# Wider pipeline lag, and split-queue weight loads extended to every second chunk with an earlier issue point

A Trainium2 kernel in Tile, reviewed for correctness before it was run.

## The reference

~~~python
import numpy as np
import jax
import jax.numpy as jnp
def _softmax(x, axis=-1):
    return jax.nn.softmax(x, axis=axis)
def _gelu(x):
    return jax.nn.gelu(x, approximate=True)
def _silu(x):
    return jax.nn.silu(x)
def _sigmoid(x):
    return jax.nn.sigmoid(x)
def _layernorm(x, axis=-1, eps=1e-5):
    m = jnp.mean(x, axis=axis, keepdims=True)
    v = jnp.var(x, axis=axis, keepdims=True)
    return (x - m) / jnp.sqrt(v + eps)
def _scatter_add(tgt, idx, src, axis=0):
    return tgt.at[idx].add(src)
def _segment_sum(src, seg, n):
    return jax.ops.segment_sum(src, seg, n)
kernel_name = 'mk_rec_standalone_d1_rec_d1349f'
def setup_inputs(seed: int = 0):
    np.random.seed(seed)
    _w = jnp.asarray
    def _rec_inputs():
        import jax
        import jax.numpy as jnp
        _rk = jax.random.key(seed)
        r_inputs = 7.22013e-05 + 1.00017 * jax.random.normal(jax.random.fold_in(_rk, 1), (1024, 32, 128), jnp.float32)
        return r_inputs
    r_inputs = _rec_inputs()
    def _L0_rec_setup():
        import jax, jax.numpy as jnp
        import numpy as np
        import itertools
        FIELD_SIZE = 32
        EMBED_SIZE = 128
        _pairs = np.array(list(itertools.combinations(range(FIELD_SIZE), 2)), dtype=np.int32)
        I_IDX = jnp.asarray(_pairs[:, 0])
        J_IDX = jnp.asarray(_pairs[:, 1])
        key = jax.random.key(seed)
        k1, k2 = jax.random.split(key)
        B = 2048
        P = FIELD_SIZE * (FIELD_SIZE - 1) // 2
        inputs = jax.random.normal(k1, (B, FIELD_SIZE, EMBED_SIZE), dtype=jnp.float32)
        W = jax.random.normal(k2, (P, EMBED_SIZE, EMBED_SIZE), dtype=jnp.float32) * (1.0 / np.sqrt(EMBED_SIZE))
        return {'inputs': inputs, 'W': W}
    _L0_rec_all = _L0_rec_setup()
    _L0_rec_in = {k: v for k, v in _L0_rec_all.items() if k in ('W', )}
    del _L0_rec_all
    return {
        "r_inputs": r_inputs,
        "L0_rec_W": _L0_rec_in["W"],
    }
def reference(r_inputs, L0_rec_W):
    import jax
    import jax.numpy as jnp
    def _L0_rec_ref(inputs, W):
        import jax, jax.numpy as jnp
        import numpy as np
        import itertools
        FIELD_SIZE = 32
        EMBED_SIZE = 128
        _pairs = np.array(list(itertools.combinations(range(FIELD_SIZE), 2)), dtype=np.int32)
        I_IDX = jnp.asarray(_pairs[:, 0])
        J_IDX = jnp.asarray(_pairs[:, 1])
        v_i = inputs[:, I_IDX, :]
        v_j = inputs[:, J_IDX, :]
        transformed = jnp.einsum('bpd,ped->bpe', v_i, W)
        return transformed * v_j
    y = _L0_rec_ref(r_inputs, L0_rec_W)
    return y
~~~

## The kernel before

This version passed the check below.

~~~python
from contextlib import ExitStack
import concourse.bass as bass
import concourse.tile as tile
from concourse import mybir
from concourse._compat import with_exitstack
F32 = mybir.dt.float32
F32R = mybir.dt.float32r
ALU = mybir.AluOpType
P = 128
NF = 32
NQ = NF * (NF - 1) // 2
BT = 1024
HB = 512
WC = 2
WL = 8
OG = 4
EPS = 2.0**-12
NATIVE = 5
SHARED = 16
XDLAG = 10
LAG = 2
PB = 4
WB = 3
WLEAD = 12
XAFTER = 54
XLEAD = 5
XG = 4
NE = 14
ROWS = 8 * NE
WAPART = (45, 47, 49, 51, 54, 58, 60)
BACK = 3
XAT = (313, 219, 141, 52)
OWAIT = 20
SLAG = 2
PB = 4
def _pairs():
    return [(i, j) for i in range(NF - 2, -1, -1) for j in range(i + 1, NF)]
@with_exitstack
def kernel_body(
    ctx: ExitStack,
    tc: tile.TileContext,
    xt: bass.AP,
    wt: bass.AP,
    out: bass.AP,
):
    nc = tc.nc
    pairs = _pairs()
    nchunk = NQ // WC
    xpool = ctx.enter_context(tc.tile_pool(name="x", bufs=1))
    spool = ctx.enter_context(tc.tile_pool(name="xs", bufs=2))
    rpool = ctx.enter_context(tc.tile_pool(name="wr", bufs=WB))
    wpool = ctx.enter_context(tc.tile_pool(name="ws", bufs=4))
    opool = ctx.enter_context(tc.tile_pool(name="o", bufs=1))
    ppool = ctx.enter_context(tc.tile_pool(name="ps", bufs=PB, space=bass.MemoryType.PSUM))
    x_sb = {}
    def load_x(f, pieces=1, eng=None):
        if f == 0:
            t = rpool.tile([P, WL, P], F32, tag="w", name="x_0").rearrange("p q e -> p (q e)")
        else:
            t = xpool.tile([P, BT], F32, tag=f"x{f}", name=f"x_{f}")
        s = BT // pieces
        for k in range(pieces):
            (eng or nc.sync).dma_start(out=t[:, k * s : (k + 1) * s], in_=xt[f, :, k * s : (k + 1) * s])
        x_sb[f] = t
    w_raw = {}
    mark = xpool.tile([32, 16], F32, tag="mark", name="mark")
    def move_on(k):
        nc.gpsimd.dma_start(out=mark[: 2 * k], in_=xt[0, : 2 * k, :16].rearrange("(b a) n -> a b n", a=k))
    def load_apart(dst, src):
        nc.gpsimd.dma_start(out=dst[:ROWS], in_=src[:ROWS].rearrange("(b a) m n -> a b m n", a=NE))
        nc.sync.dma_start(out=dst[ROWS:], in_=src[ROWS:])
    def load_group(k):
        t = xpool.tile([P, XG, BT], F32, tag=f"g{k}", name=f"x_g{k}")
        f = XG * k + 1
        nc.sync.dma_start(out=t, in_=xt[f : f + XG].rearrange("m d b -> (m d b)").rearrange("(d m b) -> d m b", m=XG, b=BT))
        for m in range(XG):
            x_sb[f + m] = t[:, m, :]
    def load_w(c, splits=(0, WL), eng=nc.sync):
        w_raw[c] = rpool.tile([P, WL, P], F32, tag="w", name=f"w_{c}")
        if c in WAPART:
            load_apart(w_raw[c], wt[c])
            return
        for a, b in zip(splits, splits[1:]):
            eng.dma_start(out=w_raw[c][:, a:b, :], in_=wt[c, :, a:b, :])
    scaled, taken, halved = {}, {}, {}
    def apart(inst, other, reason="the halves of a pair lie in two banks"):
        if other is not None:
            tc.declare_no_dep(inst.ins, other.ins, reason=reason)
    w_s = {}
    def split_w(c, u):
        k = c * WC % WL
        raw = w_raw[c * WC // WL][:, k : k + WC, :].rearrange("p q e -> p (q e)")
        h, l, d = [wpool.tile([P, WC * P], F32R, tag=t, name=f"{t}_{c}") for t in ("wh", "wl", "wd")]
        halved[c] = nc.scalar.mul(h, raw, 1.0 - 2.0**-13)
        apart(halved[c], halved.get(c - 4), "one engine writes both, in order")
        nc.gpsimd.tensor_tensor(l, raw, h.bitcast(F32), ALU.subtract)
        nc.gpsimd.tensor_scalar(d, h.bitcast(F32), EPS, 1.0, ALU.mult, ALU.mult)
        nc.gpsimd.tensor_tensor(d, l.bitcast(F32), d.bitcast(F32), ALU.subtract)
        w_s[c] = (h, l, d)
    x_s = {}
    later = []
    def split_x(f, a, u):
        if a == 0:
            x_s[f] = [spool.tile([P, BT], F32R, tag=t, name=f"{t}_{f}") for t in ("xh", "xl", "xd")]
        s = slice(a, a + HB)
        h, l, d = [t[:, s] for t in x_s[f]]
        nc.scalar.mul(h, x_sb[f][:, s], 1.0 - 2.0**-13)
        nc.gpsimd.tensor_tensor(l, x_sb[f][:, s], h.bitcast(F32), ALU.subtract)
        nc.gpsimd.tensor_scalar(l, l.bitcast(F32), 1.0 / EPS, 1.0, ALU.mult, ALU.mult)
        if f > NF - 2 - NATIVE - SHARED:
            later.append((min(u + XDLAG, 2 * first_q[f] + LAG - 1), d, h.bitcast(F32), l.bitcast(F32)))
        else:
            nc.gpsimd.tensor_tensor(d, h.bitcast(F32), l.bitcast(F32), ALU.subtract)
    nq0 = NATIVE * (NATIVE + 1) // 2
    c0 = nq0 // WC
    first_q = {i: q for q, (i, j) in reversed(list(enumerate(pairs)))}
    todo = []
    for c in range(c0, nchunk):
        todo.append(((c - 3) * WC + 1, max(c * WC, nq0), lambda u, c=c: split_w(c, u)))
    for i in range(NF - 2 - NATIVE, -1, -1):
        for a in range(0, BT, HB):
            todo.append((first_q[i + 1] + 1 if i < NF - 3 - NATIVE else 2, first_q[i], lambda u, i=i, a=a: split_x(i, a, u)))
    todo.sort(key=lambda t: t[1])
    load_w(0, (0, 1, WL), nc.sync)
    load_x(NF - 2, pieces=2, eng=nc.scalar)
    load_x(NF - 1, pieces=2, eng=nc.scalar)
    load_x(NF - 3)
    load_x(NF - 4)
    load_w(1, eng=nc.sync)
    for f in range(NF - 5, NF - 4 - XLEAD, -1):
        load_x(f)
    load_w(2, eng=nc.sync)
    w_at = {}
    for c in range(WB, -(-NQ // WL)):
        free = (c - WB + 1) * WL if (c - WB) * WL < nq0 else 0
        early = 0 if XAFTER < c <= XAFTER + WB else WLEAD - 6
        w_at[max(c * WL - 3 * WC - 5 - early, free)] = c
    x_at = XAFTER * WL - 11
    assert x_at not in w_at and len(w_at) == NQ // WL - WB
    w_q = {c: q for q, c in w_at.items()}
    back = []
    ngroup = NF // XG // 2
    group_at = {q: k for k, q in enumerate(XAT)}
    assert all(q < first_q[XG * k + XG + 1] for q, k in group_at.items())
    until = {f"g{k}": q - OWAIT for q, k in group_at.items()}
    used = {t: n - 9 for n, t in enumerate(("s0", "s1", "s2", *sorted(until, reverse=True)))}
    def out_tile(g):
        t = min((t for t in used if (g + 1) * OG <= until.get(t, NQ + OG)), key=used.get)
        used[t] = g
        pool = xpool if t in until else opool
        return pool.tile([P, OG, BT], F32, tag=t, name=f"ot_{g}")
    ctx.enter_context(tc.manual_schedule())
    po, ots, stores = {}, {}, []
    def first(u):
        q, h = divmod(u, 2)
        i, c = pairs[q][0], q // WC
        r = slice(q % WC * P, (q % WC + 1) * P)
        s = slice(h * HB, (h + 1) * HB)
        if h == 0:
            po[q] = ppool.tile([P, BT], F32, tag="po", name=f"po_{q}")
        if q < nq0:
            nc.tensor.matmul(po[q][:, s], w_raw[q // WL][:, q % WL, :], x_sb[i][:, s], start=True, stop=True)
        else:
            for t in (0, 1):
                m = nc.tensor.matmul(po[q][:, s], w_s[c][t][:, r], x_s[i][t][:, s], start=t == 0, stop=t == 1)
                apart(m, scaled.get(u - 1) if h else None)
            scaled[u] = nc.scalar.mul(po[q][:, s], po[q][:, s], 1.0 + EPS)
            apart(scaled[u], taken.get(q - PB), "TensorE's products, which this waits for, have waited for it")
    def second(u):
        q, h = divmod(u, 2)
        i, j = pairs[q]
        r = slice(q % WC * P, (q % WC + 1) * P)
        s = slice(h * HB, (h + 1) * HB)
        if q >= nq0:
            m = nc.tensor.matmul(
                po[q][:, s], w_s[q // WC][2][:, r], x_s[i][2][:, s], start=False, stop=True, skip_group_check=True
            )
            apart(m, scaled[u ^ 1])
        g, k = divmod(q, OG)
        if k == 0 and h == 0:
            ots[g] = out_tile(g)
        if q >= NQ - 2:
            nc.vector.tensor_tensor(ots[g][:, k, s], po[q][:, s], x_sb[j][:, s], ALU.mult)
        elif h == 1:
            taken[q] = nc.vector.tensor_tensor(ots[g][:, k, :], po.pop(q), x_sb[j], ALU.mult)
        if q >= NQ - 2:
            stores.append((u + SLAG, out[g, :, k, s], ots[g][:, k, s]))
        elif g == 0 or q >= NQ - OG:
            if h == 1:
                stores.append((u + SLAG, out[g, :, k], ots[g][:, k]))
        elif k == OG - 1 and h == 1:
            stores.append((u + SLAG, out[g], ots[g]))
    for u in range(2 * NQ + LAG + SLAG):
        q = u // 2
        if u < 2 * NQ:
            i, j = pairs[q]
            if u % 2 == 0 and j == i + 1 and XG * ngroup < i - 2 - XLEAD:
                load_x(i - 2 - XLEAD)
            first(u)
            if u == 2 * nq0:
                move_on(5)
            if u % 2 == 0 and q in group_at:
                load_group(group_at[q])
            if u % 2 == 1 and q in w_at:
                load_w(w_at[q])
                if w_at[q] in WAPART:
                    back.append(q + BACK)
            if u % 2 == 0 and q in back:
                move_on(16 - NE if q < w_q[WAPART[-1]] else 13)
            if u == 2 * x_at + 1:
                load_x(0)
        if LAG <= u < 2 * NQ + LAG:
            second(u - LAG)
        while stores and stores[0][0] <= u - LAG:
            nc.scalar.dma_start(*stores.pop(0)[1:])
        if u % 2 == 1:
            ready = [t for t in todo if t[0] <= q]
            if ready:
                ready[0][2](u)
                todo.remove(ready[0])
        while later and later[0][0] <= u:
            nc.vector.tensor_tensor(*later.pop(0)[1:], ALU.subtract)
    assert not todo and not later and not stores
def kernel(**inputs):
    import numpy as _np
    import concourse.bacc as _bacc
    from concourse.bass_utils import run_bass_kernel_spmd as _run
    perm = _np.array([i * (2 * NF - 1 - i) // 2 + j - i - 1 for i, j in _pairs()])
    x = _np.asarray(inputs["r_inputs"])
    w = _np.asarray(inputs["L0_rec_W"])
    xt = _np.ascontiguousarray(x.transpose(1, 2, 0))
    for f in range(1, XG * 4, XG):
        xt[f : f + XG] = xt[f : f + XG].transpose(1, 0, 2).copy().reshape(XG, P, BT)
    wt = _np.ascontiguousarray(w[perm].reshape(NQ // WL, WL, P, P).transpose(0, 3, 1, 2))
    for c in WAPART:
        wt[c, :ROWS] = wt[c, :ROWS].reshape(NE, 8, WL, P).transpose(1, 0, 2, 3).reshape(ROWS, WL, P).copy()
    nc = _bacc.Bacc("TRN2", target_bir_lowering=False, num_devices=1, dynamic_dma_scratch_size=2048)
    arrays, args = {}, []
    for name, a in (("xt", xt), ("wt", wt)):
        arrays[f"in_{name}_dram"] = a
        args.append(nc.dram_tensor(f"in_{name}_dram", a.shape, mybir.dt.from_np(a.dtype), kind="ExternalInput").ap())
    args.append(nc.dram_tensor("out_0_dram", (-(-NQ // OG), P, OG, BT), F32, kind="ExternalOutput").ap())
    with tile.TileContext(nc) as tc:
        kernel_body(tc, *args)
    r = _run(nc, [arrays], core_ids=[0])
    got = r.results[0]["out_0_dram"]
    y = _np.empty((BT, NQ, P), _np.float32)
    y[:, perm, :] = got.transpose(3, 0, 2, 1).reshape(BT, -1, P)[:, :NQ]
    return y
~~~

## The change

The kernel computes all 496 field-pair products on one core. It emulates fp32 with split float32r matmuls and streams 62 weight chunks through three raw SBUF buffers that also host `x_0` for a while. The change routes every even weight chunk from 12 to 60 partly through the GpSimd DMA queue and issues those loads four pairs sooner, so that the slower path is hidden. It also moves the correction product and the evacuation one half-step later (`LAG = 3`), giving ScalarE's rescale more time before TensorE needs it.

~~~diff
--- before.py
+++ after.py
@@ -17,18 +17,19 @@
 EPS = 2.0**-12
 NATIVE = 5
 SHARED = 16
 XDLAG = 10
-LAG = 2
+LAG = 3
 PB = 4
 WB = 3
 WLEAD = 12
+WSOON = 4
 XAFTER = 54
 XLEAD = 5
 XG = 4
 NE = 14
 ROWS = 8 * NE
-WAPART = (45, 47, 49, 51, 54, 58, 60)
+WAPART = tuple(range(12, 62, 2))
 BACK = 3
 XAT = (313, 219, 141, 52)
 OWAIT = 20
 SLAG = 2
@@ -133,8 +134,10 @@
     w_at = {}
     for c in range(WB, -(-NQ // WL)):
         free = (c - WB + 1) * WL if (c - WB) * WL < nq0 else 0
         early = 0 if XAFTER < c <= XAFTER + WB else WLEAD - 6
+        if c in WAPART:
+            early += WSOON
         w_at[max(c * WL - 3 * WC - 5 - early, free)] = c
     x_at = XAFTER * WL - 11
     assert x_at not in w_at and len(w_at) == NQ // WL - WB
     w_q = {c: q for q, c in w_at.items()}
~~~

## The check

The check is the build for the chip, then a run in the instruction-level simulator with its race detector on. The run must end, and the outputs must be finite and agree with the reference within bounds. The ways it can end:

A. it passes
B. a data race: two accesses to the same memory (SBUF, PSUM or DRAM) that nothing orders, a PSUM bank conflict among them
C. a semaphore race: a wait that different increments can meet, or an increment or clear that is not ordered with a wait and can change what the wait sees
D. deadlock or hang: instructions wait on each other for ever, whether the build finds the cycle, the simulator stops, or the run times out
E. NaN or inf turns up in an output or on the way
F. wrong values: finite, but they differ from the reference by more than the check allows
G. a read of memory that was never written or still holds another tile's data, or an access out of bounds
H. the build refuses the kernel: no space, an operand or instruction that the hardware rules do not allow, or a check of the builder such as low-precision accumulation
I. the chip stops the program with an error

## The review, before the run

**LAG = 3, PSUM.** `po` has 4 buffers of two banks, which is all 8 banks. `po[q]` is last read in loop step 2q+4, and `po[q+4]` is first written in step 2q+8. This is safe. Each half is one 2 KiB bank, so the `apart` declarations between halves still name different banks. `scaled[u ^ 1]` exists by the time `second` asks for it.

**LAG = 3, split tiles.**
- `w_s[c-4]` is last read in step 4c-13+3 = 4c-10, and `split_w(c)` first writes in step 4c-9. The margin is one step, which is enough.
- `x_s[i+2]` is last read in step 2·first_q[i+1]+2, and `split_x(i)` starts no earlier than +3. This is safe.
- The deferred `xd` subtraction is bounded by `2 * first_q[f] + LAG - 1`, before its first reader. This is safe.

**Output tiles.** Stores move with LAG. A slot among `s0..s2` is reused at least three groups later, and group loads come at least 20 pairs after the last output in their tag. Both are safe.

**Data layout.** The host permutes `wt[c, :ROWS]` for the same `WAPART` tuple that the kernel reads. The rearranged pattern in `load_apart` is on the DRAM side, and the SBUF destination is plain. This is safe.

**Numerics.** The arithmetic and the accumulation order within a bank are unchanged. The ScalarE rescale does not disturb the written bits left by the `start` matmul (the Trainium skill, PSUM page).

**w_at keys.** All 59 are distinct and 421 is not among them, so the assert holds.

**Raw weight slots (tag "w", 3 buffers).** Chunk c is read by four `split_w` calls, the last ready at q = 8c+1. Even chunks now load at 8c-21. The tile three back is finished at 8(c-3)+1 = 8c-23, so steady state has two pairs to spare. From chunk 12 on, rows are long enough that `split_x` does not push a `split_w` past its ready point.

The exception is the window where `x_0` borrows a slot:
- `w_54` loads at 432-21 = 411. Its last reader, `split_w(219)`, becomes ready at (219-3)·2+1 = 433.
- `x_0` loads at `x_at` = 421. Its only readers, `split_x(0, ...)`, become ready at first_q[1]+1 = 436.
- `w_55` loads at 440-11 = 429 and is read until 441.
- `w_56` has `early = 0` from the XAFTER rule, then `early += WSOON` gives 4. It loads at 448-11-4 = 433. Before the change this was 437.

At u = 867 (q = 433) the loop reaches `load_w(w_at[q])` before `ready[0][2](u)`. All three slots then belong to tiles with readers still to come: `x_0`, `w_54` and `w_55`.

Chunk 56 is even, so it goes through `load_apart`, whose first write is `nc.gpsimd.dma_start(out=dst[:ROWS], ...)`. That DMA needs a slot. Releasing any of the three needs a GpSimd `tensor_tensor(l, raw, ...)` or the matching `split_x` subtract, and these stand later in the same GpSimd stream.

Under `tc.manual_schedule()` the written order should hold, so GpSimd would wait on itself. The XAFTER rule existed to load chunks 55 to 57 later around this window, and the added term takes most of that delay back for 56.

**Order swap.** Chunk 58 now loads at 443, ahead of 57 at 445. By then `x_0` (about 438) and `w_55` (441) are free, so a free-list allocator copes. A strict rotation would give chunk 60 (459) the slot of 58, which is live until 465.

The place deserving least trust is `early += WSOON` applied to chunk 56. The remaining doubt is whether the scheduler may move the GpSimd subtraction ahead of the blocked DMA.

A 0.19, B 0.03, C 0.01, D 0.70, E 0.01, F 0.02, G 0.02, H 0.02, I 0.00

Forecast: D

## The result

The version deadlocked.

~~~text
DeadlockException: Deadlock detected!
Tile w_56_6497 (needed by I-6499, InstDMACopy from kernel.py::72) is waiting for a slot of tag 'w' of pool 'wr' (bufs=3); all of that tag's slots are held by w_54_6182, w_55_6439, x_0_6325.
If the tiles on a line above must be live at the same time, raise bufs= for their tag or give some of them another tag.
  line 246, in kernel: with tile.TileContext(nc) as tc:
~~~

## The repair

A later version passed the same check. Against the failing version:

~~~diff
--- before.py
+++ after.py
@@ -22,7 +22,6 @@
 PB = 4
 WB = 3
 WLEAD = 12
-WSOON = 4
 XAFTER = 54
 XLEAD = 5
 XG = 4
@@ -87,7 +86,7 @@
     def apart(inst, other, reason="the halves of a pair lie in two banks"):
         if other is not None:
             tc.declare_no_dep(inst.ins, other.ins, reason=reason)
-    w_s = {}
+    w_s, spent = {}, []
     def split_w(c, u):
         k = c * WC % WL
         raw = w_raw[c * WC // WL][:, k : k + WC, :].rearrange("p q e -> p (q e)")
@@ -98,6 +97,8 @@
         nc.gpsimd.tensor_scalar(d, h.bitcast(F32), EPS, 1.0, ALU.mult, ALU.mult)
         nc.gpsimd.tensor_tensor(d, l.bitcast(F32), d.bitcast(F32), ALU.subtract)
         w_s[c] = (h, l, d)
+        if (c + 1) * WC % WL == 0:
+            spent.append(c * WC // WL)
     x_s = {}
     later = []
     def split_x(f, a, u):
@@ -135,13 +136,12 @@
     for c in range(WB, -(-NQ // WL)):
         free = (c - WB + 1) * WL if (c - WB) * WL < nq0 else 0
         early = 0 if XAFTER < c <= XAFTER + WB else WLEAD - 6
-        if c in WAPART:
-            early += WSOON
-        w_at[max(c * WL - 3 * WC - 5 - early, free)] = c
+        if c not in WAPART:
+            w_at[max(c * WL - 3 * WC - 5 - early, free)] = c
     x_at = XAFTER * WL - 11
-    assert x_at not in w_at and len(w_at) == NQ // WL - WB
-    w_q = {c: q for q, c in w_at.items()}
+    assert x_at not in w_at and len(w_at) == NQ // WL - WB - len(WAPART)
     back = []
+    w_next = list(WAPART)
     ngroup = NF // XG // 2
     group_at = {q: k for k, q in enumerate(XAT)}
     assert all(q < first_q[XG * k + XG + 1] for q, k in group_at.items())
@@ -206,10 +206,8 @@
                 load_group(group_at[q])
             if u % 2 == 1 and q in w_at:
                 load_w(w_at[q])
-                if w_at[q] in WAPART:
-                    back.append(q + BACK)
             if u % 2 == 0 and q in back:
-                move_on(16 - NE if q < w_q[WAPART[-1]] else 13)
+                move_on(16 - NE if w_next else 13)
             if u == 2 * x_at + 1:
                 load_x(0)
         if LAG <= u < 2 * NQ + LAG:
@@ -221,6 +219,9 @@
             if ready:
                 ready[0][2](u)
                 todo.remove(ready[0])
+        if w_next and (XAFTER if w_next[0] == XAFTER + 2 else w_next[0] - WB) in spent:
+            load_w(w_next.pop(0))
+            back.append(q + BACK)
         while later and later[0][0] <= u:
             nc.vector.tensor_tensor(*later.pop(0)[1:], ALU.subtract)
     assert not todo and not later and not stores
~~~

## Which parts matter

Each of these was run through the same check:

- only the part of the repair at lines 90 to 90 (from `w_s = {}`) of the failing version: deadlocked, as before
- the repair without its part at lines 25 to 25 (from `WSOON = 4`) of the failing version: passed the check

## Why

**The fault.** Three lines combine. `WAPART = tuple(range(12, 62, 2))` makes chunk 56 a split-queue chunk, and it was not one before. `early += WSOON` then applies to it on top of `early = 0` from the `XAFTER` rule, so its key is 448 - 6 - 5 - 4 = 433 instead of 437. In the loop body, `load_w(w_at[q])` stands before `ready[0][2](u)`.

**Code order.** The holders come first:
- `w_54` is loaded at q = 432 - 21 = 411, loop step u = 823.
- `x_0` is loaded at `x_at` = 421, u = 843.
- `w_55` is loaded at q = 440 - 11 = 429, u = 859.

The waiter, `load_w(56)`, comes at q = 433, u = 867. The releases all come later in the code:
- The last reads of `w_54` are in `split_w(219)`, ready at (219 - 3)·2 + 1 = 433. That is the same step, but below the load.
- `x_0` is read only by the two `split_x(0, ...)` calls, ready from 435 + 1 = 436.
- `w_55` is read until `split_w(223)`, ready at 441.

At u = 867 all three slots of tag `w` are therefore held by tiles that still have readers to come. The message lists exactly these: "all of that tag's slots are held by w_54_6182, w_55_6439, x_0_6325".

**Who waits for whom.** `w_56` waits for a slot. The nearest release, `w_54`, needs GpSimd's `nc.gpsimd.tensor_tensor(l, raw, ...)` of `split_w(219)`. That stands behind the GpSimd half of `load_apart`, which writes the same unplaced tile. So, if GpSimd keeps the written order, the wait closes on itself.

**What the repair does.** `split_w` appends a chunk to `spent` once its last readers have been written. The split-queue chunks leave `w_at`. They are loaded after the `ready` block, and only when the freeing tile is in `spent`.

For chunk 56 that tile is 54. By count, the load still falls in step u = 867, but now below `split_w(219)`. The slot's last readers then precede the load in code order, so this cures the cycle and does not merely silence the check.

**What does not matter.** The repair without its deletion of `WSOON = 4` passed. The constant has no use left there, because another part removes `early += WSOON`. The part `w_s, spent = {}, []` alone deadlocked as before, because it only makes an unused list. The new assert count, `w_next` in `move_on` and the moved `back.append` follow from the chunks leaving `w_at`. `LAG = 3` and the wide `WAPART` stay in the passing version, so neither is a fault on its own.

**Not settled.** No run separates the new load position from the removal of `early += WSOON`. Leaving `WSOON` off for `XAFTER < c <= XAFTER + WB` would put chunk 56 back at 437, after `split_w(219)`; not run.

The tool names kernel.py line 72. Counted out, that is `nc.sync.dma_start(out=dst[ROWS:], in_=src[ROWS:])`, the SyncEngine half, and the message does not say why that half is reported. It also does not print what each holder's release waits for; that link is read from the code. Whether a load on SyncEngine alone at 433 would have deadlocked was not run.

## On a chip

The build stops, so no program reached a chip. If the same order were emitted with a slot wait on the GpSimd half, it would hang: the code puts the freeing subtraction later in the same stream, and the Trainium skill (DMA: Bandwidth & Descriptors) says a DMA's semaphore wait is held on the issuing sequencer before dispatch.

## The review in hindsight

The review was right, and it named the waiter and all three holders. The deciding step was to work out chunk 56 by itself instead of trusting the steady-state margin: "`w_56` has `early = 0` from the XAFTER rule, then `early += WSOON` gives 4." It then compared positions inside a single step: "At u = 867 (q = 433) the loop reaches `load_w(w_at[q])` before `ready[0][2](u)`." Comparing q values alone would have shown 433 against 433 and left the question open.

One detail differs from the tool. The review has the slot requested by `load_apart`'s first write, the GpSimd DMA. The message gives kernel.py::72, which counts to the SyncEngine half. The account of GpSimd waiting on itself still fits the code, but the message does not confirm it.

The review also said that releasing a slot needs a GpSimd instruction. `split_w` has ScalarE read the raw tile as well, in `nc.scalar.mul(h, raw, 1.0 - 2.0**-13)`. That does not change the account, since the GpSimd read is needed for the release as well.

## What to carry to other kernels

When a prefetch is moved earlier, recompute for every trip the last reader of the tile whose slot it needs, especially where another tile borrows a slot of the same tag. A margin that holds in the steady state says nothing about such a window. If load and last reader fall in the same trip, compare their order inside the loop body and the engines they are issued on. Issuing the load from a record that the last reader has been written, as the repair does with `spent`, keeps that order for the tile it names; which tile frees the slot must still be worked out, as the repair's special case for chunk 56 shows.
